# A change to a kernel

A Trainium2 kernel in Tile. Each change is traced through the code before it is run; then its result is given, and at the end why.

## The inputs

The reference program's inputs, by name, type and shape:

~~~text
x: float32 [384, 1024]
src: int32 [6528]
dst: int32 [6528]
edge_type_5: int32 [6528]
L0_gnn_edge_type_weights: float32 [4]
L0_gnn_wq: float32 [1024, 1024]
L0_gnn_bq: float32 [1024]
L0_gnn_wk: float32 [1024, 1024]
L0_gnn_bk: float32 [1024]
L0_gnn_wv: float32 [1024, 1024]
L0_gnn_bv: float32 [1024]
L0_gnn_wiq: float32 [1024, 1024]
L0_gnn_biq: float32 [1024]
L0_gnn_wik: float32 [1024, 1024]
L0_gnn_bik: float32 [1024]
L0_gnn_wiv: float32 [1024, 1024]
L0_gnn_biv: float32 [1024]
L0_gnn_wo: float32 [1024, 1024]
L0_gnn_bo: float32 [1024]
~~~

## The kernel

This version passes the check below. Parts that the changes do not touch are left out, as marked.

~~~python
from contextlib import ExitStack
import concourse.bass as bass
import concourse.tile as tile
from concourse import mybir
from concourse.masks import make_identity
from concourse._compat import with_exitstack
F32 = mybir.dt.float32
F32R = mybir.dt.float32r
# ... lines 9 to 14 stand in the diff
AX = mybir.AxisListType
N, D, NT, KT, NP = 384, 1024, 3, 8, 8
E = 6528
EC = E // 128
# ... lines 19 to 21 left out
def gnn_kernel(ctx: ExitStack, tc: tile.TileContext, x, edges, erows, etw, wq, wk, wv, wiq, wik, wiv, wo,
               bcol, bo, out):
    nc = tc.nc
    const = ctx.enter_context(tc.tile_pool(name="const", bufs=1))
    big = ctx.enter_context(tc.tile_pool(name="big", bufs=1))
    wpool = ctx.enter_context(tc.tile_pool(name="wpool", bufs=4))
    work = ctx.enter_context(tc.tile_pool(name="work", bufs=2))
# ... lines 29 to 41 stand in the diff
    chunks += [("iv", k) for k in range(8)] + [("k", m) for m in range(8)]
    for p in range(8):
        chunks += [("iq", p), ("ik", p)]
    chunks += [("o", k) for k in range(8)]
    W = {"v": wv, "q": wq, "k": wk, "iq": wiq, "ik": wik, "iv": wiv, "o": wo}
    raw, whl = {}, {}
    NCH = len(chunks)
    def load(w):
        if w >= NCH:
            return
# ... lines 52 to 69 stand in the diff
                nc.vector.tensor_scalar(hi, raw[w], sc, None, op0=OP.mult)
            else:
                nc.scalar.activation(hi, raw[w], AF.Copy, scale=sc)
        elif dve:
            nc.vector.tensor_copy(hi, raw[w])
        else:
            nc.scalar.activation(hi, raw[w], AF.Copy)
    def split_lo(w, eng=None):
        if w < NCH:
# ... lines 79 to 108 stand in the diff
    xt = [xall[:, t * D:(t + 1) * D] for t in range(NT)]
    xn = [xall[:, (NT + t) * D:(NT + t + 1) * D] for t in range(NT)]
    ert = work.tile([128, N], F32, tag="e", name="er", bufs=EB)
    er = ert[:, :2 * EC].bitcast(I32)
    for t in range(NT):
        nc.sync.dma_start(xt[t], x[t * 128:(t + 1) * 128, :])
    nc.sync.dma_start(er, erows)
    load(0)
    ed = const.tile([128, 3 * EC], I32, name="ed")
    nc.sync.dma_start(ed, edges)
    load(1)
    bc = const.tile([128, 48], F32, name="bc")
    nc.sync.dma_start(bc, bcol)
    ew = const.tile([128, 4], F32, name="ew")
    nc.sync.dma_start(ew, etw.partition_broadcast(128))
    ident = const.tile([128, 128], F32, name="ident")
    make_identity(nc, ident)
    upper = const.tile([128, 128], F32, name="upper")
    small = const.tile([128, 48], F32, name="small")
    epsc, sq, dump = (small[:, c:c + 1] for c in range(3))
    w8, vmax = small[:, 4:16], small[:, 16:24]
# ... lines 130 to 137 stand in the diff
    key, cnt, val = (edge[:, c, :] for c in range(3))
    idx = edge[:, 3, :].bitcast(I32)
    tmpe = ed.bitcast(F32).rearrange("p (a c) -> p a c", a=3)
    tabs = [dram.tile([CELLS + 128, 1], F32, name=f"tab{g}") for g in range(NTAB)]
    ma = const.tile([128, NT, N], F32, name="ma")
    krow = dram.tile([EC, 128], F32, name="krow")
    zero = work.tile([128, N], F32, tag="e", name="zero", bufs=EB)
    mbt = {}
    def mask_consts():
        nc.gpsimd.memset(upper, 1.0)
        nc.gpsimd.memset(ones, 1.0)
        nc.gpsimd.affine_select(upper, upper, pattern=[[1, 128]], compare_op=OP.is_gt, fill=0.0, base=0,
                                channel_multiplier=-1)
        nc.gpsimd.iota(dump.bitcast(I32), pattern=[[0, 1]], base=CELLS, channel_multiplier=1)
# ... lines 152 to 182 left out
    kf = ert[:, :2 * EC]
# ... lines 184 to 189 left out
    PA = 6
# ... lines 191 to 194 left out
    def key_load(g, s):
        if s == 0:
            t = work.tile([128, 2, NT, N], F32, tag="pt", name="rows")
            krv[g] = t.rearrange("p a k n -> p (a k n)")
        c0, c1 = parts(g)[s]
        dst = krv[g][:, s * PA * 128:(s * PA + c1 - c0) * 128]
# ... lines 201 to 213 left out
    def mask_index(j0, j1):
        k, n, i, t0 = (a.rearrange("p (r j) -> p r j", r=NTAB)[:, :, j0:j1] for a in (key, cnt, idx, tmpe[:, 0, :]))
        nc.vector.scalar_tensor_tensor(t0, n, 2.0 * CELLS, k, op0=OP.mult, op1=OP.add)
        nc.vector.tensor_scalar(i, t0, w8[:, 8:9], None, op0=OP.min)
    def mask_scatter(i):
        c = sc_order[i]
        nc.gpsimd.indirect_dma_start(out=tabs[c // RNG],
                                     out_offset=bass.IndirectOffsetOnAxis(ap=idx[:, c:c + 1], axis=0),
                                     in_=val[:, c:c + 1], in_offset=None)
    def mask_load(g):
        assert nsc[0] == EC
        if g % 2 == 0:
            mbt["t"] = work.tile([128, 2, NT, N], F32, tag="pt", name="mbs")
        mbt[g] = mbt["t"][:, g % 2, :, :]
        nc.gpsimd.dma_start(mbt[g], tabs[g][:CELLS, :].rearrange("(j p m) o -> p j (m o)", p=128, m=N))
    def mask_select(g):
        nc.vector.copy_predicated(ma, mbt[g].bitcast(I32), mbt[g])
    hT = gtile("g1")
# ... lines 232 to 238 stand in the diff
        nc.vector.bn_aggr(lnt[:, 2 * t:2 * t + 2],
                          lnt[:, 30 + 12 * t:42 + 12 * t].rearrange("p (a b) -> p a b", a=2))
        if t < 2:
            nc.scalar.mul(negm[:, t:t + 1], lnt[:, 2 * t:2 * t + 1], -1.0)
    def ln_root():
        nc.scalar.activation(root, var, AF.Sqrt, bias=epsc, scale=0.25)
        nc.scalar.activation(vq, var, AF.Identity, bias=epsc, scale=0.25)
    def ln_rstd():
        nc.vector.reciprocal(inv, root)
        nc.vector.tensor_tensor(inv, inv, vq, OP.mult)
# ... lines 249 to 255 stand in the diff
    def ln_sub(t, c0, c1, eng):
        src, dst = xt[t][:, c0:c1], xn[t][:, c0:c1]
        if eng is nc.scalar:
            nc.scalar.activation(dst, src, AF.Identity, bias=negm[:, t:t + 1])
        elif eng is nc.gpsimd:
            nc.gpsimd.tensor_tensor(dst, src, lnt[:, 2 * t:2 * t + 1].to_broadcast([128, c1 - c0]), OP.subtract)
        else:
            nc.vector.tensor_scalar(dst, src, lnt[:, 2 * t:2 * t + 1], None, op0=OP.subtract)
# ... lines 264 to 270 stand in the diff
            pss.append(ps)
        return pss
    def ln_hi(t, half, ps, eng=None):
        hi = hT[:, 0, half * 4:half * 4 + 4, t * 128:(t + 1) * 128]
        if eng is None:
            nc.scalar.activation(hi, ps.rearrange("p (k n) -> p k n", k=4), AF.Relu)
        else:
            eng.tensor_scalar(hi, ps.rearrange("p (k n) -> p k n", k=4), 0.0, None, op0=OP.max)
    def ln_lo(t, half, ps):
        hi = hT[:, 0, half * 4:half * 4 + 4, t * 128:(t + 1) * 128]
        lo = hT[:, 1, half * 4:half * 4 + 4, t * 128:(t + 1) * 128]
        nc.vector.scalar_tensor_tensor(lo, ps.rearrange("p (k n) -> p k n", k=4), 0.0, hi.bitcast(F32),
# ... lines 283 to 304 left out
    load(2)
    load(3)
    for s in range(NTAB):
# ... lines 308 to 311 left out
    ln_sub(2, 0, 512, nc.vector)
    ln_sub(2, 512, D, nc.vector)
    p1 = ln_transpose(1)
    warm(WARM[2])
# ... lines 316 to 327 stand in the diff
    ln_root()
    ln_lo(0, 0, p0[0])
    ln_lo(1, 0, p1[0])
# ... lines 331 to 337 left out
    split(1, nc.gpsimd)
    split_hi(2)
    softplus_b()
    mask_keys()
    def mm3(ps, lhi, llo, rhi, rlo, first, last):
        nc.tensor.matmul(ps, lhi, rhi, start=first, stop=False)
        nc.tensor.matmul(ps, lhi, rlo, start=False, stop=False)
        nc.tensor.matmul(ps, llo, rhi, start=False, stop=last)
    def colmm(ps, w, src, k):
        hi, lo = whl[w]
        mm3(ps[:, :N], hi[:, k * 128:(k + 1) * 128], lo[:, k * 128:(k + 1) * 128],
            src[:, 0, k, :], src[:, 1, k, :], k == 0, k == KT - 1)
# ... lines 350 to 367 stand in the diff
            post.append(lambda: nc.vector.scalar_tensor_tensor(vT[:, 1, k, :], vF[:, k, :], u_v, vT[:, 0, k, :],
                                                               op0=OP.mult, op1=OP.subtract))
    w = 0
    pend, post = [], []
    def flush(last=False):
        while pend:
            pend.pop(0)()
        while last and post:
            post.pop(0)()
    def slot_head(w):
        if w > 0:
            split_hi(w + 2)
# ... lines 380 to 398 stand in the diff
            slot_head(w)
            ps = bank("g")
            if w == 0:
                al = (0, N)
                for a, b, ks, (n0, n1) in ((0, 0, range(KT), (0, 256)), (0, 0, range(KT), (256, N)),
                                           (1, 0, range(4), al), (0, 1, range(4), al), (1, 0, range(4, KT), al),
                                           (0, 1, range(4, KT), al)):
                    for k in ks:
                        nc.tensor.matmul(ps[:, n0:n1], whl[0][a][:, k * 128:(k + 1) * 128], src[:, b, k, n0:n1],
                                         start=(a == b == k == n0 == 0), stop=(b == 1 and k == KT - 1))
            else:
                for k in range(KT):
                    colmm(ps, w, src, k)
                    if w == 1 and k == 3:
                        ln_row()
                        flush()
                    if k == 6:
# ... lines 416 to 426 stand in the diff
    def extra_v(m):
        detect(m)
    def detect(s):
# ... lines 430 to 432 left out
        if s < NTAB:
            table_clear(s)
        if 3 <= s < 6:
            key_load(1, s - 3)
        if 9 <= s < 12:
            key_load(2, s - 9)
# ... lines 439 to 458 stand in the diff
            mask_detect(sc_order[i])
            if i + 1 == NTAB * JI[1]:
                mask_index(JI.pop(0), JI[0])
# ... lines 462 to 467 left out
    def scatters(n):
        for _ in range(n):
# ... lines 470 to 472 left out
    g2 = gtile("g2").rearrange("p a k n -> p (a k n)")
    vF = g2.bitcast(F32)[:, 0:KT * N].rearrange("p (k n) -> p k n", k=KT)
    vT = g2.bitcast(F16)[:, 2 * KT * N:].rearrange("p (a k n) -> p a k n", a=2, k=KT)
# ... lines 476 to 483 stand in the diff
        for t in range(NT):
            for h in range(2):
                mm3(accs[t * 2 + h], vT[:, 0, k, t * 128:(t + 1) * 128], vT[:, 1, k, t * 128:(t + 1) * 128],
                    hi[:, h * 512:(h + 1) * 512], lo[:, h * 512:(h + 1) * 512], k == 0, k == KT - 1)
        bounds(w)
        detects(2)
# ... lines 490 to 499 stand in the diff
        nc.vector.tensor_reduce(vmax[:, i:i + 1], accs[i], axis=AX.X, op=OP.max, apply_absolute_value=True)
    def v2_top():
        nc.vector.tensor_tensor(u_sum, u_v, u_iv, OP.mult)
        nc.vector.tensor_tensor(t_sum, t_v, t_iv, OP.mult)
        nc.vector.tensor_scalar(bias_ao, bc[:, 40:48], u_sum, None, op0=OP.mult)
        nc.vector.tensor_reduce(vmax[:, 6:7], bias_ao, axis=AX.X, op=OP.max, apply_absolute_value=True)
        nc.vector.tensor_reduce(t_v2, vmax[:, 0:7], axis=AX.X, op=OP.max)
    def v2_scale():
        ps = bank("g")
        nc.tensor.transpose(ps[:, :128], t_v2.to_broadcast([128, 128]), ident)
# ... lines 510 to 519 stand in the diff
    def extra_k(m):
# ... lines 521 to 815 stand in the diff
    import numpy as np
    import concourse.bacc as bacc
    from concourse.bass_utils import run_bass_kernel_spmd
    def rows(w):
        return np.ascontiguousarray(np.asarray(w).reshape(8, 128, 8, 128).transpose(0, 3, 2, 1)).reshape(8, 128, 1024)
    def cols(w):
        return np.ascontiguousarray(np.asarray(w).T).reshape(8, 128, 1024)
    ins = {
        "x": np.asarray(x),
        "edges": np.ascontiguousarray(np.concatenate(
            [np.asarray(a).reshape(EC, 128).T for a in (src, dst, edge_type_5)], axis=1)),
# ... lines 827 to 831 left out
        "bcol": np.ascontiguousarray(np.concatenate(
            [np.asarray(b).reshape(8, 128).T for b in (L0_gnn_bq, L0_gnn_bk, L0_gnn_bv, L0_gnn_biq, L0_gnn_bik, L0_gnn_biv)],
            axis=1)),
# ... lines 835 to 838 left out
    for name, a in ins.items():
        arrays[f"in_{name}_dram"] = a
        args.append(nc.dram_tensor(f"in_{name}_dram", a.shape, mybir.dt.from_np(a.dtype), kind="ExternalInput").ap())
    args.append(nc.dram_tensor("out_0_dram", (N, D), F32, kind="ExternalOutput").ap())
# ... lines 843 to 846 left out
~~~

## The check

Each version is built for the chip and then run in the instruction-level simulator with its race detector on. The run must end, and the outputs must be finite and agree with the reference within bounds. A version can fail by a data race, a semaphore race, a deadlock, NaN or inf, wrong values, a read of memory that it has not written, or a refusal by the build. The simulator fills memory that was never written with NaN and refuses most reads of bytes that still belong to an earlier tile. Tile gives a tile its slot at its first write; tiles of one tag take their slots in the order in which the code first writes them, while other ready work may be reordered; a deadlock over slots is found when the kernel is built.

## Change 1, to the kernel above

~~~diff
--- before.py
+++ after.py
@@ -9,6 +9,7 @@
 I32 = mybir.dt.int32
 F16 = mybir.dt.float16
 PSC = 32768.0
+LN_PSC = 10.397207708399179
 BF16 = mybir.dt.bfloat16
 AF = mybir.ActivationFunctionType
 OP = mybir.AluOpType
@@ -29,13 +30,20 @@
     psum = ctx.enter_context(tc.tile_pool(name="psum", bufs=2, space=bass.MemoryType.PSUM))
     dram = ctx.enter_context(tc.tile_pool(name="dram", bufs=1, space=bass.MemoryType.DRAM))
     ctx.enter_context(tc.manual_schedule())
+    ACT, DVE, POOL, SP = nc.scalar, nc.vector, nc.gpsimd, nc.sync
     EB = 6
     NTAB, RNG = 3, EC // 3
     JI = [0, 1, 3, 5, 8, 11, 14, RNG]
     WARM = (20, 6, 0)
+    PRE, RATE, RATE2, AVLAG = 11.3, 2.72, 2.72, 6
+    ON_POOL = {(j, 1) for j in range(24)}
+    SUMS = {w: 1 for w in range(5, 16)}
+    SUMS.update({w: 1 + w % 2 for w in range(16, 24)})
+    SUMS.update({w: 1 for w in range(24, 32)})
+    SUMS[24] = 2
     DETECTS = (0, 3, 6, 2, 2, 2, 4, 4, 4, 2, 2, 2, 2, 2, 2, 2)
     def bank(tag):
-        return psum.tile([128, 512], F32, tag=tag, name=tag, bufs={"g": 3, "a": 1}.get(tag, 2))
+        return psum.tile([128, 512], F32, tag=tag, name=tag, bufs={"g": 3, "a": 1, "s": 4}[tag])
     def gtile(tag):
         return big.tile([128, 2, KT, N], F32R, tag=tag, name=tag)
     chunks = [("v", m) for m in range(8)] + [("q", m) for m in range(8)]
@@ -52,18 +60,24 @@
         n, m = chunks[w]
         raw[w] = wpool.tile([128, D], F32, tag="raw", name="raw", bufs=4)
         nc.sync.dma_start(raw[w], W[n][m])
+    def scaled(w):
+        return w > 33 or w == 32
     def weight_scale(w):
-        return {"iv": u_iv, "o": u_o}.get(chunks[w][0])
-    def split_hi(w, dst=None, dve=False):
+        n = chunks[w][0]
+        if n in ("iq", "ik"):
+            return u_g[n[1]] if scaled(w) else None
+        return {"iv": u_iv, "o": u_o}.get(n)
+    def planes_of(w):
+        if chunks[w][0] not in ("iv", "o"):
+            whl[w] = [wpool.tile([128, D], F32R, tag="whl", name="whl", bufs=8) for _ in range(2)]
+        else:
+            t = wpool.tile([128, 2, D], F16, tag="whl", name="whl", bufs=8)
+            whl[w] = [t[:, 0, :], t[:, 1, :]]
+    def split_hi(w, dve=False):
         if w >= NCH:
             return
-        if dst is None:
-            t = wpool.tile([128, 2, D], F32R, tag="whl", name="whl", bufs=4)
-            dst = t.rearrange("p a n -> p (a n)")
+        planes_of(w)
         sc = weight_scale(w)
-        if sc is not None:
-            dst = dst.bitcast(F16)
-        whl[w] = dst[:, 0:D], dst[:, D:2 * D]
         hi = whl[w][0]
         if sc is not None:
             if dve:
@@ -79,30 +93,33 @@
             hi, lo = whl[w]
             sc = weight_scale(w)
             if sc is not None:
+                hi = hi.bitcast(F32) if chunks[w][0] in ("iq", "ik") else hi
                 nc.vector.scalar_tensor_tensor(lo, raw[w], sc, hi, op0=OP.mult, op1=OP.subtract)
             else:
                 (eng or nc.vector).tensor_tensor(lo, raw[w], hi.bitcast(F32), OP.subtract)
-    scan = big.tile([128, 3, D], F32, tag="g4", name="scan")
-    def scan_load(i):
-        if 0 <= i < 16:
-            nc.sync.dma_start(scan[:, i % 3, :], (wiv if i < 8 else wo)[i % 8])
-    def scan_sum(i):
-        if 0 <= i < 16:
-            x = scan[:, i % 3, :]
-            nc.scalar.activation(x, x, AF.Abs, accum_out=l1[:, 1 + i // 8, i % 8:i % 8 + 1])
-            if i % 8 == 7:
-                nc.scalar.activation(l1b[:, 1 + i // 8, :], l1[:, 1 + i // 8, :], AF.Copy)
+    scans = [("iv", m, 1) for m in range(8)] + [("iq", m, 2) for m in range(8)] + [("ik", m, 3) for m in range(8)]
+    scans += [("o", m, 4) for m in range(8)]
+    scan, nscan = [big.tile([128, 3, D], F32, tag="g5", name="scan")], [0, 0]
+    def scan_load(n):
+        for i in range(nscan[0], min(nscan[0] + n, nscan[1] + 3, 32)):
+            SP.dma_start(scan[0][:, i % 3, :], W[scans[i][0]][scans[i][1]])
+            nscan[0] = i + 1
+    def scan_sum(n):
+        for i in range(nscan[1], min(nscan[1] + n, nscan[0])):
+            x, (_, m, j) = scan[0][:, i % 3, :], scans[i]
+            ACT.activation(x, x, AF.Abs, accum_out=l1[:, j, m:m + 1])
+            nscan[1] = i + 1
     def power(t, u, src):
         nc.vector.tensor_reduce(t, src, axis=AX.X, op=OP.max)
         nc.vector.tensor_scalar(t.bitcast(I32), t.bitcast(I32), 0x7F800000, None, op0=OP.bitwise_and)
         nc.vector.tensor_scalar(t, t, 1.0e-30, 2.0 ** -14, op0=OP.max, op1=OP.mult)
         nc.vector.reciprocal(u, t)
-    def bound(i, t, u):
-        ps = bank("g")
-        nc.tensor.matmul(ps[:, 0:8], ones.to_broadcast([128, 128]), l1b[:, i, :], start=True, stop=True)
+    def bound(i, t, u, tag="g"):
+        ps = bank(tag)
+        nc.tensor.matmul(ps[:, 0:8], ones.to_broadcast([128, 128]), l1h[:, i, 0:8], start=True, stop=True)
         power(t, u, ps[:, 0:8])
-    def split(w, lo_eng=None, dst=None, hi_dve=False):
-        split_hi(w, dst, hi_dve)
+    def split(w, lo_eng=None):
+        split_hi(w)
         split_lo(w, lo_eng)
     G3 = gtile("g3")
     xall = G3.bitcast(F32).rearrange("p a k n -> p (a k n)")
@@ -130,8 +147,8 @@
     t_v, u_v, t_iv, u_iv, t_v2, u_v2, t_o, u_o, t_sum, u_sum, t_out = (small[:, c:c + 1] for c in range(24, 35))
     ones = small[:, 36:37].bitcast(BF16)[:, 0:1]
     bias_ao = small[:, 40:48]
-    l1 = const.tile([128, 3, 8], F32, name="l1")
-    l1b = const.tile([128, 3, 8], BF16, name="l1b")
+    l1 = const.tile([128, 5, 9], F32, name="l1")
+    l1h = l1.bitcast(BF16).rearrange("p a (c two) -> p a c two", two=2)[:, :, :, 1]
     nc.vector.memset(epsc, EPS / 4)
     nc.scalar.activation(sq, epsc, AF.Sqrt)
     edge = const.tile([128, 4, EC], F32, name="edge")
@@ -232,7 +249,7 @@
     lnt = work.tile([128, N], F32, tag="e", name="lnt", bufs=EB)
     var, negm, root, vq, inv, rstd = (lnt[:, c:c + NT] for c in (4, 8, 12, 16, 20, 24))
     var = lnt[:, 1:2 * NT:2]
-    rrow = work.tile([128, 2, N], F32R, tag="qs", name="rrow").bitcast(F32)[:, 0, :]
+    rrow = work.tile([128, N], F32, tag="rb", name="rrow", bufs=2)
     def ln_bn(t, h):
         nc.vector.bn_stats(lnt[:, 30 + 12 * t + 6 * h:36 + 12 * t + 6 * h], xt[t][:, h * 512:(h + 1) * 512])
     def ln_mean(t):
@@ -249,7 +266,7 @@
         nc.vector.tensor_tensor(root, root, inv, OP.add)
         nc.vector.reciprocal(rstd, root)
     def ln_row():
-        ps = bank("t")
+        ps = bank("s")
         for t in range(NT):
             nc.tensor.transpose(ps[:, t * 128:(t + 1) * 128], rstd[:, t:t + 1].to_broadcast([128, 128]), ident)
         nc.scalar.activation(rrow, ps[:, :N], AF.Copy)
@@ -264,7 +281,7 @@
     def ln_transpose(t):
         pss = []
         for half in range(2):
-            ps = bank("st"[half] if t < 2 else "ga"[half])
+            ps = bank("s" if t < 2 else "ga"[half])
             for j in range(4):
                 k = half * 4 + j
                 nc.tensor.transpose(ps[:, j * 128:(j + 1) * 128], xn[t][:, k * 128:(k + 1) * 128], ident)
@@ -316,12 +333,11 @@
     ln_hi(1, 0, p1[0])
     ln_hi(1, 1, p1[1])
     p2 = ln_transpose(2)
-    t0 = wpool.tile([128, 2, D], F32R, tag="whl", name="whl", bufs=4)
-    whl[0] = (t0[:, 0, :], t0[:, 1, :])
+    planes_of(0)
     for c in (slice(0, 512), slice(512, D)):
-        nc.scalar.activation(t0[:, 0, c], raw[0][:, c], AF.Copy)
+        ACT.activation(whl[0][0][:, c], raw[0][:, c], AF.Copy)
     for c in (slice(0, 512), slice(512, D)):
-        nc.gpsimd.tensor_tensor(t0[:, 1, c], raw[0][:, c], t0[:, 0, c].bitcast(F32), OP.subtract)
+        POOL.tensor_tensor(whl[0][1][:, c], raw[0][:, c], whl[0][0][:, c].bitcast(F32), OP.subtract)
     load(4)
     ln_hi(2, 0, p2[0], nc.vector)
     ln_hi(2, 1, p2[1])
@@ -350,18 +366,18 @@
     def evac(ps, hi, lo, bias):
         nc.scalar.activation(hi, ps[:, :N], AF.Identity, bias=bias)
         nc.vector.scalar_tensor_tensor(lo, ps[:, :N], bias, hi.bitcast(F32), op0=OP.add, op1=OP.subtract)
-    def evac_row(ps, hi, lo, bias):
+    def evac_row(ps, hi, lo, bias, then=None):
         f = work.tile([128, N], F32, tag="e", name="f", bufs=EB)
         nc.vector.tensor_tensor(f, ps[:, :N], rrow, OP.mult)
         nc.scalar.activation(hi, f, AF.Identity, bias=bias)
         post.append(lambda: nc.vector.scalar_tensor_tensor(lo, f, bias, hi.bitcast(F32), op0=OP.add, op1=OP.subtract))
+        if then:
+            post.extend(then)
     def evac_v(ps, m, bias):
         f = work.tile([128, N], F32, tag="e", name="f", bufs=EB)
         nc.vector.tensor_tensor(f, ps[:, :N], rrow, OP.mult)
         nc.scalar.activation(vF[:, m, :], f, AF.Identity, bias=bias)
         nc.scalar.activation(f, vF[:, m, :], AF.Abs, accum_out=l1[:, 0, m:m + 1])
-        if m == 7:
-            nc.scalar.activation(l1b[:, 0, :], l1[:, 0, :], AF.Copy)
     def v_planes(k):
         if 0 <= k < KT:
             nc.scalar.activation(vT[:, 0, k, :], vF[:, k, :], AF.Copy, scale=u_v)
@@ -380,19 +396,18 @@
         v_planes(w - 9)
         if w != 1:
             flush()
-        scan_sum(w - 5)
+        scan_sum(SUMS.get(w, 0))
         split_lo(w + 2)
         while post:
             post.pop(0)()
         load(w + 5)
-        scan_load(w - 3)
+        if w >= 3:
+            scan_load(3)
     def bounds(w):
         if w == 8:
             bound(0, t_v, u_v)
         if w == 13:
             bound(1, t_iv, u_iv)
-        if w == 21:
-            bound(2, t_o, u_o)
     def proj(src, dst, bidx, extra=None):
         nonlocal w
         for m in range(8):
@@ -416,11 +431,17 @@
                         bounds(w)
                     if w == 26 and k == 3:
                         v2_scale()
+                    if w == 25 and k == 3:
+                        x_turn("q")
+                    if w == 26 and k == 6:
+                        g_scale("q")
             if dst is None:
                 pend.append(lambda ps=ps, m=m: evac_v(ps, m, bc[:, bidx * 8 + m:bidx * 8 + m + 1]))
             else:
                 pend.append(lambda ps=ps, m=m: evac_row(ps, dst[:, 0, m, :], dst[:, 1, m, :],
-                                                        bc[:, bidx * 8 + m:bidx * 8 + m + 1]))
+                                                        bc[:, bidx * 8 + m:bidx * 8 + m + 1],
+                                                        [lambda: x_max("k", m, dst)] + [lambda: x_top("k")] * (m == 7)
+                                                        if bidx == 1 else None))
             if extra:
                 extra(m)
             w += 1
@@ -439,20 +460,6 @@
         detects(DETECTS[s])
         if s >= 3:
             scatters(2)
-        residual(s - 8)
-    res = big.tile([128, NT, D], F32, tag="g5", name="res")
-    xb = [res[:, t, :] for t in range(NT)]
-    bob = {}
-    def residual(k):
-        if k == 0:
-            t = work.tile([128, 2, 2, N], F32R, tag="ks", name="bot")
-            bob["b"] = t.bitcast(F32).rearrange("p a k n -> p (a k n)")[:, 0:D]
-            nc.sync.dma_start(bob["b"], bo.partition_broadcast(128))
-        if 1 <= k < 4:
-            nc.sync.dma_start(xb[k - 1], x[(k - 1) * 128:k * 128, :])
-    def residual_add(i):
-        y = res[:, i // 2, i % 2 * 512:i % 2 * 512 + 512]
-        nc.gpsimd.tensor_tensor(y, y, bob["b"][:, i % 2 * 512:i % 2 * 512 + 512], OP.add)
     nde = [0]
     def detects(n):
         for i in range(nde[0], min(EC, nde[0] + n)):
@@ -476,8 +483,47 @@
     proj(hT, None, 2, extra_v)
     qT = gtile("g3")
     proj(hT, qT, 0, extra_q)
-    vhl = big.tile([128, NT, 2 * NP, 2, 64], F16, tag="g4", name="vhl")
-    accs = [bank("ststag"[i]) for i in range(6)]
+    cols = const.tile([128, 64], F32, name="cols")
+    ncol = [0]
+    def col(n=1):
+        c = ncol[0]
+        ncol[0] += n
+        return cols[:, c:c + n]
+    GI = {"q": 2, "k": 3}
+    amax, top, t_g, u_g = ({n: col(w) for n in "qk"} for w in (8, 1, 1, 1))
+    ba = {n: col(8) for n in "qk"}
+    cc, nscale, smx, jk8 = col(), col(), col(), col(8)
+    SMALL = 2.0 ** -10
+    def x_max(n, k, src):
+        DVE.tensor_reduce(amax[n][:, k:k + 1], src[:, 0, k, :].bitcast(F32), axis=AX.X, op=OP.max,
+                          apply_absolute_value=True)
+    def x_top(n):
+        DVE.tensor_reduce(top[n], amax[n], axis=AX.X, op=OP.max)
+    def x_turn(n):
+        ps = bank("g" if n == "q" else "s")
+        nc.tensor.transpose(ps[:, :128], top[n].to_broadcast([128, 128]), ident)
+        DVE.tensor_reduce(top[n], ps[:, :128], axis=AX.X, op=OP.max)
+    def bias_sums():
+        for n in "qk":
+            b = bc[:, 24:32] if n == "q" else bc[:, 32:40]
+            ACT.activation(jk8, b, AF.Abs, accum_out=l1[:, GI[n], 8:9])
+    def g_scale(n):
+        ps = bank("g" if n == "q" else "s")
+        nc.tensor.matmul(ps[:, 0:9], ones.to_broadcast([128, 128]), l1h[:, GI[n], :], start=True, stop=True)
+        DVE.tensor_reduce(smx, ps[:, 0:8], axis=AX.X, op=OP.max)
+        DVE.scalar_tensor_tensor(smx, smx, top[n], ps[:, 8:9], op0=OP.mult, op1=OP.add)
+        DVE.tensor_scalar(t_g[n].bitcast(I32), smx.bitcast(I32), 0x7F800000, None, op0=OP.bitwise_and)
+        DVE.tensor_scalar(t_g[n], t_g[n], SMALL, 2.0 ** -14, op0=OP.max, op1=OP.mult)
+        DVE.reciprocal(u_g[n], t_g[n])
+        DVE.tensor_scalar(ba[n], bc[:, 24:32] if n == "q" else bc[:, 32:40], u_g[n], None, op0=OP.mult)
+    def common_scale():
+        DVE.tensor_tensor(cc, u_g["q"], u_g["k"], OP.mult)
+        DVE.reciprocal(nscale, cc)
+        DVE.tensor_scalar(nscale, nscale, -0.125, None, op0=OP.mult)
+    def mask_scale(j):
+        DVE.tensor_scalar(ma[:, j, :], ma[:, j, :], cc, -3.0e38, op0=OP.mult, op1=OP.max)
+    vhl = {}
+    accs = [bank("ssssag"[i]) for i in range(6)]
     for k in range(8):
         slot_head(w)
         hi, lo = whl[w]
@@ -490,10 +536,10 @@
         scatters(2)
         if k == 0:
             mask_base()
+        x_max("q", k, qT)
         w += 1
     def v2_early():
-        t = work.tile([128, 2, N], F32R, tag="nat", name="tv", bufs=2)
-        tv = t.bitcast(F32).rearrange("p a n -> p (a n)")[:, :512]
+        tv = work.tile([128, 512], F32, tag="tv", name="tv", bufs=1)
         nc.scalar.activation(tv, accs[5], AF.Copy)
         accs[5] = tv
     def v2_max(i):
@@ -510,10 +556,9 @@
         power(t_v2, u_v2, ps[:, :128])
         nc.vector.tensor_scalar(bias_ao, bias_ao, u_v2, 0.5, op0=OP.mult, op1=OP.mult)
         nc.vector.scalar_tensor_tensor(t_out, t_v2, 2.0, t_sum, op0=OP.mult, op1=OP.mult)
-        nc.vector.tensor_tensor(t_out, t_out, t_o, OP.mult)
     def v2_evac(i):
         t, h = divmod(i, 2)
-        hi, lo = (vhl[:, t, h * 8:h * 8 + 8, s, :] for s in range(2))
+        hi, lo = (vhl["t"][:, t, h * 8:h * 8 + 8, s, :] for s in range(2))
         a = accs[i].rearrange("p (a b) -> p a b", a=8)
         nc.scalar.activation(hi, a, AF.Copy, scale=u_v2)
         post.append(lambda: nc.vector.scalar_tensor_tensor(lo, a, u_v2, hi, op0=OP.mult, op1=OP.subtract))
@@ -521,295 +566,263 @@
         if m == 0:
             pend.extend((lambda i=i: v2_max(i)) for i in (3, 4))
             pend.append(v2_top)
+        if m == 2:
+            vhl["t"] = big.tile([128, NT, 2 * NP, 2, 64], F16, tag="g4", name="vhl")
         if 2 <= m < 5:
             pend.extend((lambda i=i: v2_evac(i)) for i in ((5, 0), (1, 2), (3, 4))[m - 2])
         scatters(2)
         if m >= 5:
             mask_load(m - 5)
-        if m >= 2:
-            residual_add(m - 2)
     v2_early()
     for i in (5, 0, 1, 2):
         v2_max(i)
     kT = gtile("g2")
+    x_top("q")
+    bias_sums()
     proj(hT, kT, 1, extra_k)
     flush(True)
-    ao = gtile("g1").bitcast(F16).rearrange("p a k n -> p (a k n)")[:, :2 * KT * N]
-    ao = ao.rearrange("p (a k n) -> p a k n", a=2, k=KT)
-    issues = []
-    stacks = {}
-    gps = {}
-    def qk_done(w):
-        n, p = chunks[w]
-        q2 = nc.scalar if p == 0 else nc.sync
-        nat = work.tile([128, 2, N], F32R, tag="nat", name="nat", bufs=2)
-        evac(gps[w], nat[:, 0, :], nat[:, 1, :], bc[:, (3 if n == "iq" else 4) * 8 + p:(3 if n == "iq" else 4) * 8 + p + 1])
-        nf = nat.bitcast(F32)
-        if n == "iq":
-            qs = work.tile([128, 2, N], F32R, tag="qs", name="qs")
-            qf = qs.bitcast(F32)
-            copies = [(nc.sync, qf[0:64, 0, :], nf[0:64, 0, :]), (q2, qf[64:128, 0, :], nf[0:64, 1, :]),
-                      (nc.sync, qf[0:64, 1, :], nf[64:128, 1, :]), (q2, qf[64:128, 1, :], nf[64:128, 0, :])]
-            stacks["q", p] = qs
-        else:
-            ks = work.tile([128, 2, 2, N], F32R, tag="ks", name="ks")
-            kf = ks.bitcast(F32)
-            copies = [(q2 if r else nc.sync, kf[r * 64:(r + 1) * 64, o, :, :], nf[o * 64:(o + 1) * 64, :, :])
-                      for o in range(2) for r in range(2)]
-            stacks["k", p] = ks
-        for q, a, b in copies:
-            issue = lambda q=q, a=a, b=b: q.dma_start(a, b)
-            if q is nc.scalar:
-                issues.append(issue)
-            else:
-                issue()
-    tasks, later = [], []
-    def run_later():
-        todo = later[:]
-        later.clear()
-        for f in todo:
-            f()
-    def run_tasks():
-        while tasks:
-            tasks.pop(0)()
-    def qk_head(w):
-        if pendq:
-            pendq.pop(0)()
-        if 0 < w - W0 < NTAB:
-            mask_select(w - W0)
-        split_hi(w + 2)
-        while issues:
-            issues.pop(0)()
-        eng = nc.gpsimd if (w + 2) % 2 == PAR else None
-        if w + 2 >= WO:
-            later.append(lambda: later.append(lambda: split_lo(w + 2)))
-        elif eng is None and now[0] >= 0:
-            later.append(lambda: split_lo(w + 2))
-        else:
-            split_lo(w + 2, eng)
-        load(w + 5)
-        if w == W0:
-            mask_select(0)
-    def fill_qk():
-        nonlocal w
-        for p in range(8):
-            for n in ("iq", "ik"):
-                tasks.append(lambda w=w: qk_head(w))
-                if now[0] < 0:
-                    run_tasks()
-                gps[w] = bank("g")
-                src = qT if n == "iq" else kT
-                for k in range(KT):
-                    colmm(gps[w], w, src, k)
-                    yield 3
-                pendq.append(lambda w=w: qk_done(w))
-                w += 1
-        tasks.append(lambda: pendq.pop(0)())
-    pendq = []
-    W0 = 32
-    WO = NCH - 8
-    DT = (0,)
-    PRE, RATE, RATE_O, RATE_E = 84, 7.9, 8, 8
-    WSTEPS = (35, 37, 41, 44, 47, 51)
-    PAR, ODVE = 1, ()
-    otile = {}
-    oacc = {}
-    KH = 4
-    def wo_prep(k):
-        dst = None
-        if k == 4:
-            otile[0] = gtile("g3").rearrange("p a k n -> p (a k n)")
-        if 4 <= k < 7:
-            g, b = otile[0], (k - 4) * 2048
-            dst = g[:, b:b + 2048]
-        split_hi(WO + k, dst, k in ODVE)
-        later.append(lambda: later.append(lambda: split_lo(WO + k)))
-        load(WO + k + 3)
-    def omm(t, h, k, c=(0, 512)):
-        hi, lo = (a[:, h * 512 + c[0]:h * 512 + c[1]] for a in whl[WO + k])
-        mm3(oacc[t, h][:, c[0]:c[1]], ao[:, 0, k, t * 128:(t + 1) * 128], ao[:, 1, k, t * 128:(t + 1) * 128],
-            hi, lo, k in (0, KH), k in (KH - 1, KT - 1))
-    OT = [(0, 0), (0, 1), (1, 0), (1, 1), (2, 0), (2, 1)]
-    OREADY = 18
-    now = [-1]
-    wready = [0, 0] + [99] * 6
-    def ysum(a, c=(0, 512)):
-        t, h = OT[a]
-        y = xb[t][:, h * 512 + c[0]:h * 512 + c[1]]
-        nc.vector.scalar_tensor_tensor(y, oacc[t, h][:, c[0]:c[1]], t_out, y, op0=OP.mult, op1=OP.add)
-        return y
-    ysums = []
-    def flush_y(n=6):
-        for _ in range(min(n, len(ysums))):
-            ysum(ysums.pop(0))
-    def fill_o():
-        first = [(a, k) for c in (0, 2) for a in range(3) for k in (c, c + 1)]
-        first += [(a, k) for a in range(3, 6) for k in range(KH)]
-        for a, k in first:
-            while now[0] < wready[k] or now[0] < 6 * k + OREADY:
-                yield 0
-            if k == 0:
-                oacc[OT[a]] = bank("g")
-            omm(*OT[a], k)
-            if k == KH - 1:
-                ysums.append(a)
-            yield 4
-        bank_step = (0, 0, 0, 49, 50)
-        todo = [(a, k) for k in range(KH, 7) for a in (0, 1, 3, 4, 2)]
-        while todo:
-            ready = [q for q in todo if now[0] >= max(6 * q[1] + OREADY, wready[q[1]], bank_step[q[0]])]
-            if not ready:
-                yield 0
-                continue
-            a, k = ready[0]
-            todo.remove(ready[0])
-            if k == KH:
-                oacc[OT[a]] = bank("gggss"[a])
-            omm(*OT[a], k)
-            yield 4
-    st_ps, es, sts, tps, avs, aof = {}, {}, {}, {}, {}, {}
-    S = 48
-    def do_S(i):
-        h, t = divmod(i, 3)
-        p, o = divmod(h, 2)
-        qs, ks = stacks["q", p], stacks["k", p]
-        ps = st_ps[i] = bank("s")
-        for s in range(2):
-            nc.tensor.matmul(ps[:, :N], qs[:, o, t * 128:(t + 1) * 128], ks[:, o, s, :], start=(s == 0), stop=(s == 1))
-    def do_ttr(i):
-        t = i % 3
-        e = es[i] = work.tile([128, N], F32, tag="e", name="e", bufs=EB)
-        s = sts[i] = work.tile([128, 4], F32, tag="s", name="s", bufs=10)
-        nc.vector.tensor_tensor_reduce(e, st_ps.pop(i)[:, :N], ma[:, t, :], -0.125, 3.0e38, OP.add, OP.min, s[:, 0:1])
-    def do_exp(i):
-        s = sts[i]
-        nc.scalar.activation(es[i], es[i], AF.Exp, bias=s[:, 0:1], scale=-1.0, accum_out=s[:, 1:2])
-    ptv, plv = [], []
+    g1 = gtile("g1").rearrange("p a k n -> p (a k n)")
+    aoT = g1.bitcast(F16)[:, :2 * KT * N].rearrange("p (a k n) -> p a k n", a=2, k=KT)
+    res = g1.bitcast(F32)[:, KT * N:].rearrange("p (a n) -> p a n", a=NT)
+    xb = [res[:, t, :] for t in range(NT)]
+    bob = scan[0][:, 2, :]
+    W0, WO, J = w, NCH - 8, 24
+    qk2, gps, oacc, ptv = {}, {}, {}, []
+    sps, es, sts, pls, avs, sums, rb = {}, {}, {}, {}, {}, {}, {}
+    rrd = dram.tile([8, 2 * N], F32, name="rrd")
+    TERMS = ((0, 0), (1, 0), (0, 1))
+    OT = [(0, 0, 512), (0, 512, D), (1, 0, 512), (1, 512, D), (2, 0, 512), (2, 512, 768), (2, 768, D)]
+    tasks = {}
+    def task(name, eng, dur, fn, deps=(), lag=0.2):
+        tasks[name] = (eng, dur, fn, [d for d in deps if d in tasks], lag)
     def pt_setup():
         for _ in range(2):
-            f = work.tile([128, 2, NT, N], F32, tag="pt", name="pt").rearrange("p a k n -> p (a k n)").bitcast(F16)
+            f = work.tile([128, 2 * NT * N], F32, tag="pt", name="pt").bitcast(F16)
             ptv.extend(f[:, j * 6 * N:(j + 1) * 6 * N].rearrange("p (c n) -> p c n", c=6) for j in range(2))
-        f = ptv.pop()
-        plv.extend(f[:, 2 * j:2 * j + 2, :] for j in range(3))
-    def do_norm(i):
-        s = sts[i]
-        nc.vector.reciprocal(s[:, 2:3], s[:, 1:2])
-        if i % 3 in DT:
-            nc.vector.tensor_scalar(s[:, 2:3], s[:, 2:3], PSC, None, op0=OP.mult)
+    def chunk_mm(c, k):
+        if k == 0:
+            gps[c] = bank("g")
+        colmm(gps[c], c, qT if chunks[c][0] == "iq" else kT, k)
+    def qk_hi(c):
+        n, p = chunks[c]
+        g = n[1]
+        t = qk2[g, p] = work.tile([128, 2, N], F16, tag=g + "2", name=g + "2", bufs=3)
+        if scaled(c):
+            ACT.activation(t[:, 0, :], gps[c][:, :N], AF.Identity, bias=ba[g][:, p:p + 1])
         else:
-            nc.gpsimd.tensor_tensor(es[i], es[i], s[:, 2:3].to_broadcast([128, N]), OP.mult)
-    planes = {}
-    def do_high(i):
-        planes[i] = plv[i // 3 % 3]
-        nc.scalar.activation(planes[i][:, 0, :], es[i], AF.Copy, scale=sts[i][:, 2:3])
-    def do_low(i):
-        pl = planes[i]
-        nc.vector.scalar_tensor_tensor(pl[:, 1, :], es.pop(i), sts[i][:, 2:3], pl[:, 0, :], op0=OP.mult, op1=OP.subtract)
-    def do_turn(i):
-        h, t = divmod(i, 3)
-        nc.sync.dma_start_transpose(ptv[h % 3][:, :, t * 128:(t + 1) * 128],
-                                    planes.pop(i).rearrange("p a n -> p (a n)"))
-    def turn_mm(i):
-        ps = tps[i] = bank("t")
-        for k in range(3):
-            nc.tensor.transpose(ps[:, k * 128:(k + 1) * 128], es[i][:, k * 128:(k + 1) * 128], ident)
-    def do_pt(i):
-        h, t = divmod(i, 3)
-        pt = ptv[h % 3]
-        hi, lo = (pt[:, s * 3:s * 3 + 3, t * 128:(t + 1) * 128] for s in range(2))
-        pv = tps.pop(i)[:, :N].rearrange("p (k n) -> p k n", k=3)
-        nc.scalar.activation(hi, pv, AF.Copy, scale=PSC)
-        later.append(lambda: nc.vector.scalar_tensor_tensor(lo, pv, PSC, hi, op0=OP.mult, op1=OP.subtract))
-    TERMS = ((0, 0), (1, 0), (0, 1))
-    def av_mm(p):
+            f = fq[c] = work.tile([128, N], F32, tag="f", name="f", bufs=2)
+            ACT.activation(f, gps[c][:, :N], AF.Identity, bias=ba[g][:, p:p + 1], scale=u_g[g])
+            ACT.activation(t[:, 0, :], f, AF.Copy)
+    fq = {}
+    def qk_lo(c):
+        n, p = chunks[c]
+        t = qk2[n[1], p]
+        ps = gps.pop(c)
+        if scaled(c):
+            DVE.scalar_tensor_tensor(t[:, 1, :], ps[:, :N], ba[n[1]][:, p:p + 1], t[:, 0, :],
+                                     op0=OP.add, op1=OP.subtract)
+        else:
+            DVE.tensor_tensor(t[:, 1, :], fq[c], t[:, 0, :], OP.subtract)
+    def do_S(j):
+        p, t = divmod(j, 3)
+        q, k = qk2["q", p], qk2["k", p]
+        sps[j] = [bank("s"), bank("s")]
+        for i, (a, b) in enumerate(((0, 0), (0, 1), (1, 0))):
+            for o in range(2):
+                r = slice(o * 64, o * 64 + 64)
+                nc.tensor.matmul(sps[j][o][:, :N], q[r, a, t * 128:(t + 1) * 128], k[r, b, :],
+                                 start=(i == 0), stop=(i == 2))
+    def do_ttr(j, o):
+        if o == 0:
+            sts[j] = work.tile([128, 2], F32, tag="st", name="st", bufs=5)
+            es[j] = {}
+            if j % 3 == 0:
+                sums[j // 3] = work.tile([128, 12], F32, tag="sm", name="sm", bufs=3)
+        es[j][o] = work.tile([128, N], F32, tag="e", name="e", bufs=EB)
+        DVE.tensor_tensor_reduce(es[j][o], sps[j][o][:, :N], ma[:, j % 3, :], nscale, 3.0e38, OP.add, OP.min,
+                                 sts[j][:, o:o + 1])
+        if o == 1:
+            DVE.tensor_scalar(sts[j], sts[j], LN_PSC, None, op0=OP.add)
+    def do_exp(j, o):
+        p, t = divmod(j, 3)
+        c = 3 * o + t
+        ACT.activation(es[j][o], es[j][o], AF.Exp, bias=sts[j][:, o:o + 1], scale=-1.0, accum_out=sums[p][:, c:c + 1])
+    def do_hi(j, o):
+        pls[j, o] = work.tile([128, 2, N], F16, tag="pp", name="pp", bufs=PB)
+        ACT.activation(pls[j, o][:, 0, :], es[j][o], AF.Copy)
+    def do_lo(j, o, eng):
+        eng.tensor_tensor(pls[j, o][:, 1, :], es[j][o], pls[j, o][:, 0, :], OP.subtract)
+    def do_turn(j, o):
+        p, t = divmod(j, 3)
+        SP.dma_start_transpose(ptv[(2 * p + o) % 4][:, :, t * 128:(t + 1) * 128],
+                               pls.pop((j, o)).rearrange("p a n -> p (a n)"))
+    def do_row(p):
+        SP.dma_start(rrd[p].rearrange("(c p) -> p c", p=128), sums[p][:, 6:12])
+        t = rb[p] = work.tile([128, N], F32, tag="rb", name="rb", bufs=2)
+        for o in range(2):
+            SP.dma_start(t[o * 64:o * 64 + 64, :], rrd[p, o * N:(o + 1) * N].partition_broadcast(64))
+    def do_av(p):
         ps = avs[p] = bank("a")
         for k in range(3):
             for j, (sv, sp) in enumerate(TERMS):
                 for o in range(2):
                     h = 2 * p + o
-                    nc.tensor.matmul(ps[o * 64:o * 64 + 64, :N], vhl[:, k, h, sv, :], ptv[h % 3][:, 3 * sp + k, :],
+                    nc.tensor.matmul(ps[o * 64:o * 64 + 64, :N], vhl["t"][:, k, h, sv, :], ptv[h % 4][:, 3 * sp + k, :],
                                      start=(k == 0 and j == 0), stop=(k == 2 and j == 2))
-    def do_ao(p):
-        f = aof[p] = work.tile([128, N], F32, tag="aof", name="aof")
-        nc.scalar.activation(f, avs.pop(p)[:, :N], AF.Identity, scale=0.5 / PSC, bias=bias_ao[:, p:p + 1])
-    def do_aos(p):
-        nc.scalar.activation(ao[:, 0, p, :], aof[p], AF.Copy)
-        nc.gpsimd.tensor_tensor(ao[:, 1, p, :], aof[p], ao[:, 0, p, :], OP.subtract)
-    gens = [fill_qk(), fill_o()]
-    credit = [0.0]
-    def fill(n):
-        credit[0] += n
-        while credit[0] > 0 and gens:
-            try:
-                c = next(gens[0])
-            except StopIteration:
-                gens.pop(0)
+    def ao_f(p):
+        DVE.scalar_tensor_tensor(rb[p], avs.pop(p)[:, :N], 0.5, rb[p], op0=OP.mult, op1=OP.mult)
+    def ao_hi(p):
+        ACT.activation(aoT[:, 0, p, :], rb[p], AF.Identity, bias=bias_ao[:, p:p + 1])
+    def ao_lo(p):
+        DVE.scalar_tensor_tensor(aoT[:, 1, p, :], rb.pop(p), bias_ao[:, p:p + 1], aoT[:, 0, p, :],
+                                 op0=OP.add, op1=OP.subtract)
+    def omm(a, k):
+        t, c0, c1 = OT[a]
+        if k == 0:
+            oacc[a] = bank("g" if a < 3 else "s")
+        hh, ll = (z[:, c0:c1] for z in whl[WO + k])
+        mm3(oacc[a][:, :c1 - c0], aoT[:, 0, k, t * 128:(t + 1) * 128], aoT[:, 1, k, t * 128:(t + 1) * 128],
+            hh, ll, k == 0, k == KT - 1)
+    def finish(a):
+        t, c0, c1 = OT[a]
+        y = xb[t][:, c0:c1]
+        DVE.scalar_tensor_tensor(y, oacc[a][:, :c1 - c0], t_out, y, op0=OP.mult, op1=OP.add)
+        SP.dma_start(out[t * 128:(t + 1) * 128, c0:c1], y)
+    def residual(i):
+        t, h = divmod(i, 2)
+        c = slice(h * 512, h * 512 + 512)
+        POOL.tensor_tensor(xb[t][:, c], xb[t][:, c], bob[:, c], OP.add)
+    def out_bound():
+        bound(4, t_o, u_o, "a")
+        DVE.tensor_tensor(t_out, t_out, t_o, OP.mult)
+    def k_scale():
+        g_scale("k")
+        common_scale()
+    PB = 6
+    freed, tiles = {}, []
+    for c in range(W0 - 4, NCH):
+        tiles += [c] * (1 if c >= WO else 2)
+    for c in range(W0, NCH):
+        i = tiles.index(c) + (c < WO) - 8
+        freed[c] = tiles[i] if i >= 0 else -1
+    def planes_tasks(c):
+        if c >= W0 + 5:
+            task(("load", c), "SP", 0.1, lambda: load(c), [("lo", c - 4), ("load", c - 1)], 3.5)
+        if c >= W0 + 2:
+            task(("hi", c), "ACT", 0.95 if c < WO else 1.04, lambda: split_hi(c),
+                 [("load", c), ("hi", c - 1), ("mm", freed[c], KT - 1), "g_k"])
+            task(("lo", c), "DVE", 1.2, lambda: split_lo(c), [("hi", c)])
+    task("sel0", "DVE", 1.27, lambda: mask_select(0))
+    task("x_k", "PE", 0.3, lambda: x_turn("k"), (), 0.6)
+    task("g_k", "PE", 0.1, k_scale, ["x_k"], 2.4)
+    task("g_kd", "DVE", 2.0, lambda: None, ["x_k"])
+    task("sel1", "DVE", 1.27, lambda: mask_select(1), ["sel0"])
+    task("sel2", "DVE", 1.27, lambda: mask_select(2), ["sel1"])
+    for t in range(NT):
+        task(("ms", t), "DVE", 0.33, lambda t=t: mask_scale(t), ["sel2", "g_k"])
+    task("pt", "SP", 0.0, pt_setup, ["sel2"])
+    for t in range(NT):
+        task(("xb", t), "SP", 0.1, lambda t=t: SP.dma_start(xb[t], x[t * 128:(t + 1) * 128, :]), (), 3)
+    task("bob", "SP", 0.1, lambda: SP.dma_start(bob, bo.partition_broadcast(128)), (), 3)
+    for p in range(8):
+        for n in ("iq", "ik"):
+            c = W0 + 2 * p + (n == "ik")
+            planes_tasks(c)
+            for k in range(KT):
+                task(("mm", c, k), "PE", 0.51, lambda c=c, k=k: chunk_mm(c, k), [("lo", c), ("qlo", c - 3)] if k == 0 else [])
+            task(("qhi", c), "ACT", 0.56 if scaled(c) else 0.97, lambda c=c: qk_hi(c),
+                 [("mm", c, 7), "g_k" if n == "ik" else "", ("S", 3 * p - 7)])
+            task(("qlo", c), "DVE", 0.53, lambda c=c: qk_lo(c), [("qhi", c)])
+        for j in range(3 * p, 3 * p + 3):
+            t = j % 3
+            task(("S", j), "PE", 0.56, lambda j=j: do_S(j),
+                 [("qlo", W0 + 2 * p), ("qlo", W0 + 2 * p + 1), ("ttr", j - 2, 0), ("ttr", j - 2, 1)])
+            for o in range(2):
+                task(("ttr", j, o), "DVE", 0.54 + 0.1 * o, lambda j=j, o=o: do_ttr(j, o),
+                     [("S", j), ("lo", j - 3, o), ("ms", j), ("ttr", j, 0) if o else "", ("row", p - 3)])
+            for o in range(2):
+                task(("exp", j, o), "ACT", 0.6, lambda j=j, o=o: do_exp(j, o), [("ttr", j, 1)])
+                task(("ehi", j, o), "ACT", 0.41, lambda j=j, o=o: do_hi(j, o),
+                     [("exp", j, o)] + [("turn", j - 3, a) for a in range(2)])
+                e = POOL if (j, o) in ON_POOL else DVE
+                task(("lo", j, o), "POOL" if e is POOL else "DVE", 1.0 if e is POOL else 0.55,
+                     lambda j=j, o=o, e=e: do_lo(j, o, e), [("ehi", j, o)])
+                task(("turn", j, o), "SP", 0.7, lambda j=j, o=o: do_turn(j, o), [("lo", j, o), ("av", p - 2), "pt"], 2.0)
+        task(("rec", p), "DVE", 0.11, lambda p=p: DVE.reciprocal(sums[p][:, 6:12], sums[p][:, 0:6]),
+             [("exp", j, o) for j in range(3 * p, 3 * p + 3) for o in range(2)])
+        task(("row", p), "SP", 0.3, lambda p=p: do_row(p), [("rec", p), ("aolo", p - 2)], 6.0)
+        if p == 0:
+            task("ob", "PE", 0.1, out_bound)
+        task(("av", p), "PE", 1.66, lambda p=p: do_av(p),
+             [("turn", j, o) for j in range(3 * p, 3 * p + 3) for o in range(2)] + [("aof", p - 1), "ob"])
+        task(("aof", p), "DVE", 0.5, lambda p=p: ao_f(p), [("av", p), ("row", p)])
+        task(("aohi", p), "ACT", 0.5, lambda p=p: ao_hi(p), [("aof", p)])
+        task(("aolo", p), "DVE", 0.53, lambda p=p: ao_lo(p), [("aohi", p)])
+    for i in range(6):
+        task(("res", i), "POOL", 1.2, lambda i=i: residual(i), [("xb", i // 2), "bob", ("lo", 20, 1)])
+    for k in range(8):
+        planes_tasks(WO + k)
+        for a in range(7):
+            task(("o", a, k), "PE", 0.64 if a < 5 else 0.32, lambda a=a, k=k: omm(a, k),
+                 [("lo", WO + k), ("aolo", k)] + ([("qlo", WO - 3 + a)] if a < 3 else [("ttr", J - 1 - (a < 5), a % 2)] if k == 0 else []))
+            if k == 7:
+                task(("fin", a), "DVE", 0.6, lambda a=a: finish(a), [("o", a, 7), ("res", 2 * OT[a][0] + (a > 4) + (a in (1, 3)))], 2.0)
+    stream = [("mm", c, k) for c in range(W0, WO) for k in range(KT)]
+    stream += [("o", a, k) for k in range(6) for a in range(3)]
+    stream += [("o", a, k) for k in range(6) for a in range(3, 7)] + [("o", a, 6) for a in range(7)]
+    first = int(PRE / 0.51)
+    pe, cr = stream[:first], 0.0
+    pe.insert(9, "x_k")
+    pe.insert(13, "g_k")
+    stream = stream[first:]
+    for j in range(J + AVLAG + 1):
+        if j < J:
+            pe.append(("S", j))
+        for half in range(2):
+            cr += RATE / 2 if j < J else RATE2 / 2
+            while cr > 0 and stream:
+                cr -= tasks[stream[0]][1]
+                pe.append(stream.pop(0))
+            if half == 0 and j == 5:
+                pe.append("ob")
+            if half == 0 and j >= AVLAG and (j - AVLAG) % 3 == 0 and (j - AVLAG) // 3 < 8:
+                pe.append(("av", (j - AVLAG) // 3))
+    pe += stream + [("o", a, 7) for a in range(7)]
+    at, now = {}, 0.0
+    for n in pe:
+        at[n] = now
+        now += tasks[n][1]
+    users = {n: [] for n in tasks}
+    for n, t in tasks.items():
+        for d in t[3]:
+            users[d].append(n)
+    due = {}
+    def needed(n):
+        if n not in due:
+            eng, dur, _, _, lag = tasks[n]
+            d = min([needed(u) for u in users[n]], default=now) - dur - lag
+            due[n] = min(d, at.get(n, d))
+        return due[n]
+    import sys
+    sys.setrecursionlimit(10000)
+    end, free, left = {}, dict.fromkeys(("PE", "ACT", "DVE", "POOL", "SP"), 0.0), dict(tasks)
+    while left:
+        best = None
+        for n, (eng, dur, _, deps, lag) in left.items():
+            if eng == "PE" and n != pe[0]:
                 continue
-            if c == 0:
-                credit[0] = 0.0
-                return
-            credit[0] -= c
-    fill(PRE)
-    pt_setup()
-    wp = 2
-    t_at, a_at = {}, {}
-    for h in range(16):
-        for t in (1, 2):
-            t_at.setdefault(3 * h + 7 if h < 15 else 3 * h + 5 + t, []).append(3 * h + t)
-        if h % 2:
-            a_at[3 * h + 10 if h < 15 else 3 * h + 9] = h // 2
-    for i in range(S + 12):
-        now[0] = i
-        r = RATE if len(gens) == 2 else RATE_O if i < S else RATE_E
-        fill(r / 2)
-        if i < S:
-            do_S(i)
-        fill(r / 2)
-        if 0 <= i - 1 < S:
-            do_ttr(i - 1)
-        run_later()
-        if 0 <= i - 4 < S and (i - 4) % 3 in DT:
-            do_low(i - 4)
-        if 0 <= i - 2 < S:
-            do_exp(i - 2)
-        if 0 <= i - 3 < S:
-            do_norm(i - 3)
-            if (i - 3) % 3 in DT:
-                do_high(i - 3)
-        for x in t_at.get(i, []):
-            turn_mm(x)
-        if i in a_at:
-            av_mm(a_at[i])
-        for x in t_at.get(i - 1, []):
-            do_pt(x)
-        if i - 1 in a_at:
-            do_ao(a_at[i - 1])
-        if i - 2 in a_at:
-            do_aos(a_at[i - 2])
-        run_tasks()
-        if 0 <= i - 4 < S and (i - 4) % 3 in DT:
-            do_turn(i - 4)
-        if i in WSTEPS:
-            wo_prep(wp)
-            wready[wp] = i + 3
-            wp += 1
-        flush_y()
-    while gens:
-        now[0] = 999
-        fill(999)
-    flush_y()
-    def finish(a, c=(0, 512)):
-        t, h = OT[a]
-        y = ysum(a, c)
-        nc.sync.dma_start(out[t * 128:(t + 1) * 128, h * 512 + c[0]:h * 512 + c[1]], y)
-    for a in range(5):
-        omm(*OT[a], 7)
-        finish(a)
-    for c in ((0, 256), (256, 512)):
-        oacc[OT[5]] = bank("t")
-        for k in range(KH, 8):
-            omm(*OT[5], k, c)
-        finish(5, c)
+            if all(d in end for d in deps):
+                start = max([free[eng]] + [end[d] for d in deps])
+                key = (start, needed(n))
+                if best is None or key < best[0]:
+                    best = key, n
+        (start, _), n = best
+        eng, dur, fn, _, lag = left.pop(n)
+        free[eng] = start + dur
+        end[n] = start + dur + lag
+        if eng == "PE":
+            pe.pop(0)
+        fn()
 def kernel(x, src, dst, edge_type_5, L0_gnn_edge_type_weights, L0_gnn_wq, L0_gnn_bq, L0_gnn_wk, L0_gnn_bk,
            L0_gnn_wv, L0_gnn_bv, L0_gnn_wiq, L0_gnn_biq, L0_gnn_wik, L0_gnn_bik, L0_gnn_wiv, L0_gnn_biv,
            L0_gnn_wo, L0_gnn_bo):
~~~

### Trace

1. The hunks, in order.
   - Constants: adds `LN_PSC`, engine aliases, `PRE`/`RATE`/`SUMS`. `bank` becomes g 3, a 1, s 4, and tag t goes.
   - Planes: `whl` goes from 4 slots of 8 KiB to 8 of 4 KiB. `weight_scale` gains iq/ik.
   - `scan` moves from g4 to g5 and covers 32 chunks. `l1` becomes [128,5,9], and `l1h` replaces `l1b`.
   - LN: `rrow` moves to tag rb. The transposes for t < 2 and `ln_row` use bank s.
   - Projections: `evac_row` takes `then`. `x_turn`, `g_scale`, `x_max` and `bias_sums` are new. The old residual goes.
   - v2: `tv` gets its own tag, `vhl` is created at m == 2, and `t_o` moves into `out_bound`.
   - Attention and output: rewritten as a task list with tags q2, k2, f, e, st, sm, pp, rb, pt and DRAM `rrd`. `aoT` and `res` share g1.

2. PSUM is 3+1+4 = 8 banks of 2 KiB, exactly full. `accs` takes "ssssag": four s, one a, one g. `v2_early` copies accs[5] out. The others are read by `v2_evac` at m = 2..4 (w = 26..28), before `x_turn("k")` asks for an s bank. Any `bank("t")` in an omitted line would be a KeyError; those lines are left out.

3. SBUF by tag, slots included. Removed: qs 6, ks 12, nat 6, aof 3 KiB, s 320 B. Added: rb 3, tv 2, q2 4.5, k2 4.5, pp 9, f 3 KiB, plus st 160, sm 192, cols 256 B and a little in `l1`. That is 27.3 KiB out against about 26.7 KiB in. `whl` stays at 32 KiB, and g4 and g5 at 12 KiB each. The footprint does not grow.

4. Do the scan sums arrive in time? w = 5..15 give 11. w = 16..23 give 1,2,1,2,1,2,1,2 = 12, total 23. w = 24 gives 2, and w = 25..31 give 7: 32. Loads run at most three ahead (`nscan[1] + 3`) and refill after the sum. iv sums 0..7 are done at w = 12, and `bound(1)` is at 13. iq sums 8..15 are done by w = 19, and `g_scale("q")` is at 26. ik and o are complete before `g_k` and `ob`. All are on time.

5. `l1h` views each fp32's upper bf16 half (`[:, :, :, 1]`), a truncation below 1 percent. Scaled values reach at most about 2^15 · 1.01, under the fp16 maximum. Column 8 is read only for rows 2 and 3, and `bias_sums` writes both. `bound` reads 0:8 only, so no unwritten column is read.

6. `amax`: `x_max("q", k, qT)` runs at w = 16..23, and qT chunk 7 is evacuated by the flush in `slot_head(16)`. For k, the inner lambdas take `m` from the outer lambda's default argument, so each keeps its own index. `flush(True)` drains `post`, including `x_top("k")`, before the task `x_k`. `cols` uses 16+2+2+2+16+3+8 = 49 of 64.

7. Scaling: chunk 32 is scaled by u_q, ready at w = 26, while `split_hi(32)` is at w = 30. Chunk 33 is unscaled, so `qk_hi` applies `scale=u_g[g]` and the scaled bias. Chunks 34 and up wait for "g_k". S then carries cc, `mask_scale` multiplies `ma` by cc after all three selects, and nscale is -0.125/cc. exp gains ln 32768 in its bias, so values peak at 32768, fp16-safe. The sum carries the same factor, and `ao_f` divides by it. With typical magnitudes u is around 1, so the low fp16 plane keeps about 2^-24. The algebra agrees.

8. New operand: `tensor_tensor_reduce(..., nscale, 3.0e38, ...)` passes a [128,1] AP where -0.125 stood. The Vector engine can take pointer scalars (the Trainium skill, VectorE perf modes, scalar operands), and only one tensor input is in PSUM. Whether this particular builder call accepts it is not shown. This remains a risk.

9. `do_S`: heads 0 and 1 use partitions 0:64 and 64:128, two row tiles. The Trainium skill's PSUM page says different row tiles must not write one bank together. `sps[j] = [bank("s"), bank("s")]` gives each its own bank. Reuse two steps on waits for both ttr reads. Closed.

10. Slot waits against the PE order:
   - s: S(j) depends on ttr(j-2).
   - g: mm(c,0) depends on qlo(c-3).
   - q2/k2, 3 slots: qhi depends on S(3p-7), the last S of p-3.
   - e, 6 slots: ttr(j) depends on lo(j-3).
   - pp: ehi depends on both turns of j-3.
   - sm: ttr depends on row(p-3). rb: row(p) depends on aolo(p-2).
   - pt, 4 heads: turn depends on av(p-2).
   - raw: load(c) depends on lo(c-4).
   - whl: freed[36] = tiles[9] = 32, and freed[48] = tiles[32] = 44.
   Each names the last reader or, for the g bank of the unscaled chunk 33, a task behind it.

11. Could a dependency be dropped by `if d in tasks`? The "lo" of 32 and 33 were emitted earlier by `slot_head`, and mm(30) by `proj`. The "ms" of j ≥ 3 is covered by j = 0..2 through the lo(j-3) chain. ("lo", c) and ("lo", j, o) differ in length. Hi(48) needs u_o: no edge to "ob", but mm(44,7) is stream item 104. 22 are in `first`, so 82 · 0.51 = 41.8 falls near j = 15, while "ob" is at j = 5. So `u_o` is written first.

12. Can the PE list block itself?
   - int(11.3/0.51) = 22. S(0) needs 16 mm, and S(3p) needs 16p+16 against about 22+16p.
   - The remaining mm work is 106 · 0.51 = 54.06, to j near 19.9. The o tasks for a < 3 add 11.52, to 65.58 / 2.72 = 24.1.
   - o(3,0) needs ttr(22,1) and o(5,0) needs ttr(23,1). S(23) enters before them.
   - o(a,5) starts near j = 23.4, and av(5) is at 21. av(6) is at 24 and o(·,6) near 28. av(7) is at 27, and k = 7 comes last.
   Every PE task appears once and in an order that its dependencies allow, so `best` is never None.

13. g1: 6144 words. `aoT` fills the first 3072 and `res` the last 3072. The first writes wait for hT's readers. `bob` lands in scan slot 2, last summed at index 29, within w ≤ 31. `finish` waits for res index 5 for both a = 5 and a = 6, half 1 of row tile 2.

14. `do_row`: column 3·o+t goes to flat o·384+t·128+p, the query order. The broadcast reads the same `rrd` row through a tracked DRAM tile, which supplies the completion wait the Trainium skill's DMA page asks for. All transposes are on SP, so there is one transposing stream. ptv uses h % 4 for both writer and reader.

15. No fault was found. The riskiest new access is the two-row-tile S write into shared-tag banks, closed by `sps[j] = [bank("s"), bank("s")]` and the ttr(j-2) dependencies. The remaining doubts are the AP scale of the reduce and the omitted lines. The forecast is a pass.

Verdict before the run: it passes the check (chance of passing: 79 in 100).

### Result

The version passed the check.

## Why change 1 passed

A near version deadlocked:

~~~text
DeadlockException: Deadlock detected!
Tile s_1479 (needed by I-1480, InstMatmult from kernel.py::504) is waiting for a slot of tag 's' (without tag= or offset=, a tile's tag is its name) of pool 'psum' (bufs=4); all of that tag's slots are held by s_1084, s_1085, s_1086, s_1087.
If the tiles on a line above must be live at the same time, raise bufs= for their tag or give some of them another tag.
  line 856, in kernel: with tile.TileContext(nc) as tc:
~~~

From that version to this one:

~~~diff
--- before.py
+++ after.py
@@ -501,5 +501,5 @@
         DVE.tensor_reduce(top[n], amax[n], axis=AX.X, op=OP.max)
     def x_turn(n):
-        ps = bank("s")
+        ps = bank("g" if n == "q" else "s")
         nc.tensor.transpose(ps[:, :128], top[n].to_broadcast([128, 128]), ident)
         DVE.tensor_reduce(top[n], ps[:, :128], axis=AX.X, op=OP.max)
@@ -509,5 +509,5 @@
             ACT.activation(jk8, b, AF.Abs, accum_out=l1[:, GI[n], 8:9])
     def g_scale(n):
-        ps = bank("s")
+        ps = bank("g" if n == "q" else "s")
         nc.tensor.matmul(ps[:, 0:9], ones.to_broadcast([128, 128]), l1h[:, GI[n], :], start=True, stop=True)
         DVE.tensor_reduce(smx, ps[:, 0:8], axis=AX.X, op=OP.max)
@@ -711,5 +711,5 @@
         if c >= W0 + 2:
             task(("hi", c), "ACT", 0.95 if c < WO else 1.04, lambda: split_hi(c),
-                 [("load", c), ("hi", c - 1), ("mm", freed[c], KT - 1)])
+                 [("load", c), ("hi", c - 1), ("mm", freed[c], KT - 1), "g_k"])
             task(("lo", c), "DVE", 1.2, lambda: split_lo(c), [("hi", c)])
     task("sel0", "DVE", 1.27, lambda: mask_select(0))
~~~

It could break most easily where the q scale needs a PSUM bank in mid-projection. `accs = [bank("ssssag"[i]) for i in range(6)]` gives all four `s` banks to accs[0..3]. Their last reads are the `v2_evac` calls pended at m = 2..4, issued at w = 27..29.

`x_turn("q")` runs at w = 25, k = 3. The near version asked for `bank("s")` there. Its message names an `s` tile needed by a matmul instruction at line 504, which the hunk header places on the `nc.tensor.transpose` in `x_turn`. All four slots were held. The evacuations need `u_v2` from `v2_scale`, whose own transpose comes later in PE order (w = 26, k = 3), so the cycle closes.

`bank("g" if n == "q" else "s")` avoids it. `v2_early` has copied accs[5] out, and at w = 25 `g` serves chunk 24 (read at `slot_head(25)`), chunk 25 and the transpose. `g_scale("q")` at w = 26, k = 6 likely would block too if it asked for `s` (not run): `v2_scale` is issued before it, but the `v2_evac` calls stand behind chunk 26's evacuation on the Scalar engine, and that needs the k = 7 matmuls queued behind `g_scale` on the PE. The k calls may use `s`, being issued after `flush(True)`.

That the request waits because all slots of its tag are held comes from the message; which reads are still to come, and their order, comes from the code.

On a chip. No chip run of this version is shown, and a pass in the simulator leaves that open.

The trace in hindsight. The forecast was right. Step 2 came closest: it names the four `s` holders and clears `x_turn("k")`, but never tests the q calls or their `g` banks, where the near version locked.

Step 2 is false in "read by `v2_evac` at m = 2..4 (w = 26..28)": those iterations only append to `pend`, and the reads are issued by `slot_head` at w = 27..29.

Step 7's "u is around 1" is a guess: `u_g` is 2^14 over the bound's power of two, so 1 needs a bound near 2^14.

The pass settles step 8's doubt about `nscale` for build and simulator, and step 2's about a leftover `bank("t")`, which rested on left-out lines.

To carry over. When a change adds a PSUM tile request in the middle of a projection, list which live accumulators hold slots of that tag and, if they hold every slot, check that at least one of them has no remaining read that depends on work queued behind the new request on the PE.
